# A change to a kernel

A Trainium2 kernel in raw Bass. Each change is traced through the code before it is run; then its result is given, and at the end why.

## The inputs

From the reference program:

~~~python
kernel_name = 'mk_gnn_preln_d1_gnn_r64_f679d0'
~~~

The reference program's inputs, by name, type and shape:

~~~text
x: float32 [100000, 128]
src: int32 [50000]
dst: int32 [50000]
edge_attr_16: float32 [50000, 16]
edge_type_2: int32 [50000]
L0_gnn_W1: float32 [146, 128]
L0_gnn_b1: float32 [128]
L0_gnn_W2: float32 [128, 128]
L0_gnn_b2: float32 [128]
L0_gnn_Ws: float32 [128, 128]
L0_gnn_bs: float32 [128]
L0_gnn_gamma: float32 [128]
L0_gnn_beta: float32 [128]
~~~

## The kernel

This version passes the check below. Parts that the changes do not touch are left out, as marked.

~~~python
from contextlib import ExitStack
import numpy as np
import concourse.bass as bass
from concourse import mybir
P = 128
D = 128
N = 100000
E = 50000
EF = 16
TYPES = 2
G = 4
BLK = G * P
EB = -(-E // BLK)
ET = EB * G
EP = EB * BLK
NB = -(-N // BLK)
NP = NB * BLK
PAIR = 2 * P
PAIRS = NP // PAIR
ROW = D + 4
DST = D
QL = 32
QH = -(-PAIRS // QL)
PAIR_BITS, QL_BITS = 8, 5
# ... lines 25 to 40 stand in the diff
        self.turn, self.slot = turn, slot
    @property
    def n(self):
        return self.turn * U + self.slot
    def back(self, k):
        return Step(self.turn + (self.slot - k) // U, (self.slot - k) % U)
    def use(self, ring):
# ... lines 48 to 67 stand in the diff
    ctx = ExitStack()
    with ctx:
        def sb(name, shape, dt=f32):
            return ctx.enter_context(nc.sbuf_tensor(name, shape, dt))
        def pb(name, shape, dt=f32):
            return ctx.enter_context(nc.psum_tensor(name, shape, dt))
        def sem(name):
            return ctx.enter_context(nc.semaphore(name))
        cst = sb("cst", [P, C_END])
        ident = cst[:, C_ID:C_ID + P]
        slot_of = cst[:, C_SLOT:C_SLOT + PAIR]
        tri = cst[:, C_TRI:C_TRI + P]
        w1_x = sb("w1_x", [D, D])
        w1_e = sb("w1_e", [TYPES + EF, D])
# ... lines 82 to 85 left out
        bs_bc = sb("bs_bc", [P, BLK])
        gamma_bc = sb("gamma_bc", [P, D])
        beta_bc = sb("beta_bc", [P, D])
        pick_rows = sb("pick_rows", [P, P], bf16)
        bs_parts = sb("bs_parts", [P, BLK], bf16)
        bs_hi = sb("bs_hi", [P, BLK], bf16)
        bs_rest = sb("bs_rest", [P, BLK])
        src_sb = sb("src_sb", [P, ET], i32)
        dst_sb = sb("dst_sb", [P, ET], i32)
        next_sb = sb("next_sb", [P, ET], i32)
        dst_f = sb("dst_f", [P, ET])
        next_f = sb("next_f", [P, ET])
        q_int = sb("q_int", [P, 2, ET], i32)
# ... lines 99 to 104 stand in the diff
        upto = sb("upto", [QH, QL])
        total = sb("total", [QH, 2])
        offset = sb("offset", [QH, 2])
        is_sorted = sb("is_sorted", [QH, 2])
        tab_f = sb("tab_f", [QH, QL, 2])
        tab_i = sb("tab_i", [QH, QL, 2], i32)
        table = sb("table", [1, QH * QL * 2], i32)
# ... lines 112 to 121 stand in the diff
        xn = sb("xn", [P, 2, G, D])
        hT = sb("hT", [D, 2, BLK])
# ... lines 124 to 149 stand in the diff
        s_x = [sem(f"x_loaded{i}") for i in range(U)]
        s_win = [sem(f"windows_loaded{i}") for i in range(R)]
        s_winx = [sem(f"extra_windows_loaded{i}") for i in range(4)]
        s_out = [sem(f"out_stored{i}") for i in range(R)]
        s_set = sem("setup_chain")
        s_passed = sem("waits_passed")
# ... lines 156 to 162 stand in the diff
        e_idx = sem("edge_indices")
        e_stats = sem("edge_stats")
        e_mom = sem("edge_moments")
# ... lines 166 to 182 stand in the diff
        n_sel = sem("node_sel")
        n_xb = sem("node_x_beta")
        n_u = sem("node_u")
        n_r = sem("node_r")
        n_stats2 = sem("node_stats2")
# ... lines 188 to 194 stand in the diff
        def extra_slot(s, q):
            return 2 * (s.slot % 2) + q
        def wait_ahead(eng, semaphore, value):
            eng.wait_ge(semaphore, value)
            eng.sem_inc(s_passed, 1)
        def load_table(eng, s):
            row = table[0:1, bass.ds(s.n * 4, 4)]
            _, v = nc.values_load_multi_w_load_instructions(
                row, engines=[eng.engine], min_val=0, max_val=EP,
                skip_runtime_bounds_check_because="the table's entries are at most EP by its construction")
            return v
        block = ctx.enter_context(nc.Block())
        @block.sync
        def _(sp):
            sp.dma_start(src_sb[:, :], src).then_inc(s_idx, 16)
# ... lines 210 to 215 stand in the diff
            sp.dma_start(w2_sb[:, :], w2).then_inc(s_w, 16)
            sp.dma_start(b1_col[:, :], b1).then_inc(s_w, 16)
            sp.dma_start(b2_bc[:, :], b2.partition_broadcast(P)).then_inc(s_w, 16)
            sp.dma_start(ws_sb[:, :], ws).then_inc(s_w, 16)
# ... lines 220 to 233 stand in the diff
                    sp.dma_start(msg_store[bass.ds(m.n, 1), :, :, :].rearrange("a p g r -> (a p) g r"),
                                 msg[:, m.slot % R, :, :]).then_inc(s_mst[m.slot % R], 16)
            run_blocks(sp, EB, 3, edge_step)
# ... lines 237 to 242 stand in the diff
            sp.wait_ge(s_tab, 16)
            sp.wait_ge(s_pad, 16)
            for i in range(R):
                sp.wait_ge(s_mst[i], 16 * len(range(i, EB, R)))
# ... lines 247 to 249 left out
            def node_step(s):
                if s.exists(NB):
# ... lines 252 to 266 stand in the diff
                        es = extra_slot(e, q)
                        with sp.If(v[2 * q + 1] > 0):
                            with sp.Fori(0, v[2 * q + 1]) as c:
                                sp.wait_ge(x_used[es], sp.snap(doubles[es]) + 1)
                                first = nc.s_assert_within(
                                    v[2 * q] + P + c * (2 * P), 0, EP,
                                    skip_runtime_bounds_check_because="windows past the first start before EP")
                                sp.dma_start(win_x[:, es, :, :],
# ... lines 275 to 286 stand in the diff
        def _(pool):
            nc.gpsimd.memset(pad_rows[:, :, :], -1.0).then_inc(s_fill, 1)
            pool.wait_ge(s_idx, 16)
            def edge_step(s):
                free = s.back(U)
                if free.exists(EB):
                    pool.wait_ge(e_norm, free.n + 1)
                nc.gpsimd.tensor_copy(idx[:, s.slot, :], src_sb[:, bass.ds(s.n * G, G)]).then_inc(e_idx, 1)
                wait_ahead(pool, e_idx, s.n + 1)
                for g in range(G):
                    pool.indirect_dma_start(
                        out=xg[:, s.slot, g, :], out_offset=None, in_=x,
                        in_offset=bass.IndirectOffsetOnAxis(ap=idx[:, s.slot, g:g + 1], axis=0),
                    ).then_inc(s_gather[s.slot], 16)
# ... lines 301 to 338 stand in the diff
                    if h.back(2).exists(NB):
                        act.wait_ge(n_u, h.back(2).n + 1)
# ... lines 341 to 358 stand in the diff
            def link(ins):
                chain[0] += 1
                ins.then_inc(s_set, 1)
                dve.wait_ge(s_set, chain[0])
            nc.vector.memset(msg[:, :, :, :], 0.0)
            link(nc.vector.memset(ones[:, :], 1.0))
            dve.wait_ge(s_w, 160)
            dve.wait_ge(s_cst, 16)
            nc.vector.tensor_copy(pick_rows[:, :], cst[:, C_ROWS:C_ROWS + P])
            link(nc.vector.tensor_copy(bs_hi[:, :], bs_bc[:, :]))
            nc.vector.tensor_copy(bs_parts[0:32, :], bs_hi[0:32, :])
            link(nc.vector.tensor_tensor(bs_rest[:, :], bs_bc[:, :], bs_hi[:, :], ALU.subtract))
            link(nc.vector.tensor_copy(bs_hi[:, :], bs_rest[:, :]))
            nc.vector.tensor_copy(bs_parts[32:64, :], bs_hi[32:64, :])
# ... lines 373 to 378 stand in the diff
                                    ALU.bitwise_and)
            nc.vector.tensor_copy(dst_f[:, :], dst_sb[:, :])
            link(nc.vector.tensor_copy(next_f[:, :], next_sb[:, :]))
            nc.vector.tensor_copy(q_f[:, :, :], q_int[:, :, :])
            link(nc.vector.tensor_tensor(next_f[:, :], next_f[:, :], dst_f[:, :], ALU.is_lt))
            nc.vector.tensor_reduce(falls[:, 0:1], next_f[:, :], axis=AX.X, op=ALU.add)
            nc.vector.tensor_reduce(falls[:, 1:2], next_f[:, :], axis=AX.X, op=ALU.add)
            for hot, k, n in ((hot_h, 0, QH), (hot_l, 1, QL)):
                last = nc.vector.tensor_tensor(hot[:, :, :], q_f[:, k, :].unsqueeze(2).to_broadcast([P, ET, n]),
                                               cst[:, C_QL:C_QL + n].unsqueeze(1).to_broadcast([P, ET, n]), ALU.is_equal)
            last.then_inc(s_hot, 1)
            def edge_step(s):
                if s.exists(EB):
                    dve.wait_ge(s_gather[s.slot], (s.turn + 1) * (16 * G))
                    for g in range(G):
                        last = nc.vector.bn_stats(stats[:, s.slot % 2, g, :], xg[:, s.slot, g, :])
                    last.then_inc(e_stats, 1)
# ... lines 396 to 422 stand in the diff
                        dve.wait_ge(s_mst[m.slot % R], m.use(R) * 16)
                    nc.vector.tensor_copy(msg[:, m.slot % R, :, DST], dst_f[:, bass.ds(m.n * G, G)])
# ... lines 425 to 439 stand in the diff
            link(nc.vector.tensor_scalar(tab_f[:, :, 1], count[:, :], total[:, 0:1], float(P - 1), ALU.max, ALU.add))
            link(nc.vector.tensor_copy(tab_i[:, :, :], tab_f[:, :, :]))
            nc.vector.tensor_scalar(tab_i[:, :, 1], tab_i[:, :, 1], 8, None, ALU.arith_shift_right).then_inc(s_tabi, 1)
            dve.wait_ge(s_tab, 16)
# ... lines 444 to 493 stand in the diff
                            with dve.Fori(0, v[2 * q + 1]):
                                done = dve.snap(doubles[es])
# ... lines 496 to 547 stand in the diff
                    if s.back(2).exists(EB):
                        pe.wait_ge(e_h, s.back(2).n + 1)
# ... lines 550 to 559 stand in the diff
                    pe.wait_ge(e_h, z.n + 1)
                    nc.tensor.matmul(ps_z[z.slot % 2][:, :], w1_x[:, :], hT[:, z.slot % 2, :], start=False, stop=True)\
                      .then_inc(e_z, 1)
                m = s.back(2)
                if m.exists(EB):
                    pe.wait_ge(e_t, m.n + 1)
                    if m.back(2).exists(EB):
                        pe.wait_ge(e_msg, m.back(2).n + 1)
                    for g in range(G):
                        last = nc.tensor.matmul(ps_m[m.slot % 2][:, g * D:(g + 1) * D],
# ... lines 570 to 577 stand in the diff
            for reg in doubles:
                pe.reg_mov(reg, 0)
            for i in range(4):
                pe.sem_inc(x_used[i], 1)
            def node_step(s):
                if s.exists(NB):
                    pe.wait_ge(n_norm, s.n + 1)
                    if s.back(2).exists(NB):
                        pe.wait_ge(n_h, s.back(2).n + 1)
                    else:
                        pe.wait_ge(e_h, EB)
                    for g in range(G):
                        last = nc.tensor.transpose(ps_t[s.slot % 2][:, g * P:(g + 1) * P], xn[:, s.slot % 2, g, :], ident)
                    last.then_inc(n_tr, 1)
                u = s.back(1)
                if u.exists(NB):
                    v = load_table(pe, u)
                    ps_u = ps_m[u.slot % 2]
                    if u.back(2).exists(NB):
                        pe.wait_ge(n_r, u.back(2).n + 1)
                    else:
                        pe.wait_ge(e_msg, EB)
# ... lines 600 to 604 left out
                    for q in range(2):
                        es = extra_slot(u, q)
                        with pe.If(v[2 * q + 1] > 0):
                            with pe.Fori(0, v[2 * q + 1]) as c:
                                pe.wait_ge(x_sel[es], pe.snap(doubles[es]) + 1)
                                for w in range(2):
                                    for k in range(2):
                                        g = 2 * q + k
                                        last = nc.tensor.matmul(ps_u[:, g * D:(g + 1) * D],
                                                                sel_x[:, es, w, k * P:(k + 1) * P], win_x[:, es, w, 0:D],
                                                                start=False, stop=False)
                                last.then_inc(x_used[es], 1)
                                pe.reg_add(doubles[es], doubles[es], 1)
                    pe.wait_ge(n_sel, u.n + 1)
                    for q in range(2):
                        for k in range(2):
                            g = 2 * q + k
                            last = nc.tensor.matmul(ps_u[:, g * D:(g + 1) * D], sel[:, u.slot % 2, q, k * P:(k + 1) * P],
                                                    win[:, u.slot % R, q, 0:D], start=False, stop=(g == G - 1))
                    last.then_inc(n_u, 1)
            run_blocks(pe, NB, 1, node_step)
def kernel(x, src, dst, edge_attr_16, edge_type_2, L0_gnn_W1, L0_gnn_b1, L0_gnn_W2, L0_gnn_b2, L0_gnn_Ws, L0_gnn_bs,
# ... lines 627 to 629 left out
    def padded(a, rows, fill=0):
        a = np.asarray(a)
        whole = np.full((rows,) + a.shape[1:], fill, a.dtype)
# ... lines 633 to 639 stand in the diff
    consts[:, C_SLOT:C_SLOT + PAIR] = np.arange(PAIR).reshape(P, 2).T.reshape(1, PAIR)
    consts[:, C_BASE:C_BASE + PAIRS] = -np.arange(0, NP, PAIR)
# ... lines 642 to 652 stand in the diff
    arrays = {f"in_{k}": np.ascontiguousarray(a) for k, a in arrays.items()}
    nc = bacc.Bacc("TRN2", target_bir_lowering=False, num_devices=1)
    args = [nc.dram_tensor(k, a.shape, mybir.dt.from_np(a.dtype), kind="ExternalInput").ap() for k, a in arrays.items()]
    out = nc.dram_tensor("out", (NP, D), mybir.dt.float32, kind="ExternalOutput").ap()
    build(nc, *args, out)
    result = run_bass_kernel_spmd(nc, [arrays], core_ids=[0])
    return result.results[0]["out"][:N]
~~~

## The check

Each version is built for the chip and then run in the instruction-level simulator with its race detector on. The run must end, and the outputs must be finite and agree with the reference within bounds. A version can fail by a data race, a semaphore race, a deadlock, NaN or inf, wrong values, a read of memory that it has not written, or a refusal by the build. The simulator fills memory that was never written with NaN and refuses most reads of bytes that still belong to an earlier tile.

## Change 1, to the kernel above

~~~diff
--- before.py
+++ after.py
@@ -25,16 +25,19 @@
 EPS = 1e-5
 U = 8
 R = 4
-PEEL = 1
+DVE_TILES = 3
 C_ID = 0
 C_SLOT = C_ID + P
 C_BASE = C_SLOT + PAIR
 C_QL = C_BASE + PAIRS
 C_TRI = C_QL + QL
 C_ROWS = C_TRI + P
-C_TYPE = C_ROWS + P
-C_EPS = C_TYPE + 1
-C_END = C_EPS + 1
+C_EPS = C_ROWS + P
+C_DIAG = C_EPS + 1
+C_FOLD = C_DIAG + G * QL
+C_END = C_FOLD + QH
+SEG = ET // G
+assert NB == 2 * EB and SEG <= P and G * QH <= P
 assert 1 << PAIR_BITS == PAIR and 1 << QL_BITS == QL and QH <= P
 class Step:
     def __init__(self, turn, slot):
@@ -48,20 +51,21 @@
         return self.turn * (U // ring) + self.slot // ring
     def exists(self, total):
         return not isinstance(self.turn, int) or 0 <= self.n < total
-def run_blocks(eng, total, lag, step):
+def run_blocks(eng, total, lag, step, peel=1):
     turns = total // U
-    for n in range(PEEL * U):
+    for n in range(peel * U):
         step(Step(n // U, n % U))
-    with eng.Fori(PEEL, turns) as turn:
+    with eng.Fori(peel, turns) as turn:
         for slot in range(U):
             step(Step(turn, slot))
     for n in range(turns * U, total + lag):
         step(Step(n // U, n % U))
-def build(nc, x, src, dst, dst_next, type_rows, ef_rows, w1, b1, w2, b2, ws, bs, gamma, beta, consts, out):
+def build(nc, x, src, dst, dst_next, types, ef_rows, w1, b1, w2, b2, ws, bs, gamma, beta, consts, out):
     f32, bf16, i32 = mybir.dt.float32, mybir.dt.bfloat16, mybir.dt.int32
     ALU, ACT = mybir.AluOpType, mybir.ActivationFunctionType
     AX = mybir.AxisListType
     messages = nc.dram_tensor("messages", (EP + 2 * P, ROW), f32, kind="Internal").ap()
+    hot_types = nc.dram_tensor("hot_types", (TYPES, ET, P), f32, kind="Internal").ap()
     msg_store = messages[0:EP, :].rearrange("(p b g) r -> b p g r", p=P, g=G)
     x_rows = x.rearrange("(b q p k) d -> b p q (k d)", q=2, p=P, k=2)
     out_rows = out.rearrange("(b q p k) d -> b p q (k d)", q=2, p=P, k=2)
@@ -99,6 +103,10 @@
         q_f = sb("q_f", [P, 2, ET])
         hot_h = sb("hot_h", [P, ET, QH], bf16)
         hot_l = sb("hot_l", [P, ET, QL], bf16)
+        type_sb = sb("type_sb", [P, ET], i32)
+        type_hot = sb("type_hot", [P, TYPES, ET])
+        type_turned = sb("type_turned", [SEG, TYPES, G * P])
+        counts = sb("counts", [G * QH, G * QL])
         falls = sb("falls", [P, 2])
         ones = sb("ones", [P, P])
         count = sb("count", [QH, QL])
@@ -112,10 +120,15 @@
         pad_rows = sb("pad_rows", [P, 2, ROW])
         xg = sb("xg", [P, U, G, D])
         idx = sb("idx", [P, U, G], i32)
-        ty = sb("ty", [TYPES, R, BLK], i32)
         ez = sb("ez", [TYPES + EF, R, BLK])
         msg = sb("msg", [P, R, G, ROW])
         stats = sb("stats", [P, 2, G, 6])
+        shift = sb("shift", [P, 2, G])
+        x_stats = sb("x_stats", [P, 2, 2 * G, 6])
+        x_moments = sb("x_moments", [P, 2, 2 * G, 2])
+        x_mv = sb("x_mv", [P, NB * G, 2])
+        x_rstd = sb("x_rstd", [P, NB * G])
+        x_shift = sb("x_shift", [P, NB * G])
         moments = sb("moments", [P, R, G, 2])
         std = sb("std", [P, R, G])
         rstd = sb("rstd", [P, 2, G])
@@ -124,26 +137,31 @@
         tT = sb("tT", [D, 2, BLK])
         xb = sb("xb", [P, U, G, D])
         win = sb("win", [P, R, 2, ROW])
+        rel = sb("rel", [P, R, 2])
         sel = sb("sel", [P, 2, 2, PAIR])
         win_x = sb("win_x", [P, 4, 2, ROW])
         sel_x = sb("sel_x", [P, 4, 2, PAIR])
-        r = sb("r", [P, R, G, D])
+        r = sb("r", [P, U, G, D])
         stats2 = sb("stats2", [P, 2, G, 6])
         moments2 = sb("moments2", [P, R, G, 2])
         std2 = sb("std2", [P, R, G])
-        rstd2 = sb("rstd2", [P, 2, G])
+        rstd2 = sb("rstd2", [P, R, G])
+        shift2 = sb("shift2", [P, R, G])
         y = sb("y", [P, R, G, D])
         ps_t = [pb(f"ps_t{i}", [D, BLK]) for i in range(2)]
         ps_z = [pb(f"ps_z{i}", [D, BLK]) for i in range(2)]
         ps_m = [pb(f"ps_m{i}", [P, BLK]) for i in range(2)]
         ps_q = pb("ps_q", [QH, BLK])
+        ps_h = pb("ps_h", [G * QH, G * QL])
         s_idx = sem("src_loaded")
         s_lists = sem("dst_loaded")
         s_cst = sem("consts_loaded")
         s_w = sem("weights_loaded")
         s_gather = [sem(f"gathered{i}") for i in range(U)]
         s_ez = [sem(f"edge_feats_loaded{i}") for i in range(R)]
-        s_ty = [sem(f"types_loaded{i}") for i in range(R)]
+        s_types = sem("types_list_loaded")
+        s_turned = sem("types_turned_stored")
+        s_xa = [sem(f"x_loaded_for_stats{i}") for i in range(U)]
         s_mst = [sem(f"messages_stored{i}") for i in range(R)]
         s_pad = sem("pad_rows_stored")
         s_tab = sem("table_ready")
@@ -156,7 +174,13 @@
         s_fill = sem("fills_done")
         s_bias = sem("bias_parts_ready")
         s_hot = sem("one_hots_ready")
+        s_thot = sem("types_hot")
+        s_ttr = sem("types_transposed")
+        s_tcp = sem("types_turned")
         s_hist = sem("histogram_ready")
+        s_folded = sem("histogram_masked")
+        s_xstd = sem("x_std_ready")
+        s_xnorm = sem("x_rstd_and_shift_ready")
         s_tot = sem("totals_ready")
         s_off = sem("offsets_ready")
         s_tabi = sem("table_computed")
@@ -166,17 +190,16 @@
         e_std = sem("edge_std")
         e_rstd = sem("edge_rstd")
         e_norm = sem("edge_normed")
-        e_type = sem("edge_types_hot")
+        x_st = sem("x_block_stats")
+        x_mo = sem("x_block_moments")
+        x_kept = sem("x_block_moments_kept")
+        e_rinv = sem("edge_inverse_std")
         e_tr = sem("edge_transposed")
         e_h = sem("edge_hT")
         e_z = sem("edge_z")
         e_t = sem("edge_tT")
         e_m = sem("edge_m")
         e_msg = sem("edge_msg")
-        n_stats = sem("node_stats")
-        n_mom = sem("node_moments")
-        n_std = sem("node_std")
-        n_rstd = sem("node_rstd")
         n_norm = sem("node_normed")
         n_tr = sem("node_transposed")
         n_h = sem("node_hT")
@@ -188,7 +211,10 @@
         n_mom2 = sem("node_moments2")
         n_std2 = sem("node_std2")
         n_rstd2 = sem("node_rstd2")
-        n_cen = sem("node_centred")
+        n_fac2 = sem("node_rstd2_shift2")
+        n_ln = [sem(f"node_normalised{i}") for i in range(2)]
+        n_gam = sem("node_times_gamma")
+        n_rel = sem("node_rel")
         n_y = sem("node_y")
         x_sel = [sem(f"extra_sel{i}") for i in range(4)]
         x_used = [sem(f"extra_used{i}") for i in range(4)]
@@ -210,6 +236,7 @@
             sp.dma_start(dst_sb[:, :], dst).then_inc(s_lists, 16)
             sp.dma_start(next_sb[:, :], dst_next).then_inc(s_lists, 16)
             sp.dma_start(cst[:, :], consts).then_inc(s_cst, 16)
+            sp.dma_start(type_sb[:, :], types).then_inc(s_types, 16)
             sp.dma_start(w1_x[:, :], w1[0:D, :]).then_inc(s_w, 16)
             sp.dma_start(w1_e[0:TYPES, :], w1[D + EF:D + EF + TYPES, :]).then_inc(s_w, 16)
             sp.dma_start(w1_e[TYPES:TYPES + EF, :], w1[D:D + EF, :]).then_inc(s_w, 16)
@@ -220,14 +247,26 @@
             sp.dma_start(bs_bc[:, :], bs.partition_broadcast(P)).then_inc(s_w, 16)
             sp.dma_start(gamma_bc[:, :], gamma.partition_broadcast(P)).then_inc(s_w, 16)
             sp.dma_start(beta_bc[:, :], beta.partition_broadcast(P)).then_inc(s_w, 16)
+            sp.wait_ge(s_tcp, 1)
+            for k in range(TYPES):
+                sp.dma_start(hot_types[k].rearrange("(c t) p -> t c p", c=G),
+                             type_turned[:, k, :].rearrange("t (c p) -> t c p", c=G)).then_inc(s_turned, 16)
+            sp.wait_ge(s_turned, 16 * TYPES)
+            def load_x(ring, slot, n):
+                sp.dma_start(xb[:, slot, :, :].rearrange("p (q k) d -> p q (k d)", q=2),
+                             x_rows[bass.ds(n, 1), :, :, :].rearrange("a p q f -> (a p) q f")).then_inc(ring[slot], 16)
             def edge_step(s):
                 if s.exists(EB):
                     if s.back(R).exists(EB):
                         sp.wait_ge(e_z, s.back(R).n + 1)
-                    sp.dma_start(ty[:, s.slot % R, :], type_rows[bass.ds(s.n, 1), :, :].rearrange("a t e -> (a t) e"))\
-                      .then_inc(s_ty[s.slot % R], 16)
+                    sp.dma_start(ez[0:TYPES, s.slot % R, :].rearrange("k (t p) -> k t p", t=G),
+                                 hot_types[:, bass.ds(s.n * G, G), :]).then_inc(s_ez[s.slot % R], 16)
                     sp.dma_start(ez[TYPES:, s.slot % R, :], ef_rows[bass.ds(s.n, 1), :, :].rearrange("a t e -> (a t) e"))\
                       .then_inc(s_ez[s.slot % R], 16)
+                    if s.back(R).exists(EB):
+                        sp.wait_ge(x_mo, s.back(R).n + 1)
+                    for i in range(2):
+                        load_x(s_xa, (2 * s.slot + i) % U, s.n * 2 + i)
                 m = s.back(3)
                 if m.exists(EB):
                     sp.wait_ge(e_msg, m.n + 1)
@@ -237,6 +276,9 @@
             sp.wait_ge(s_fill, 1)
             sp.dma_start(messages[EP:EP + 2 * P, :].rearrange("(p k) r -> p k r", k=2), pad_rows[:, :, :])\
               .then_inc(s_pad, 16)
+            sp.wait_ge(x_mo, EB)
+            for n in range(U):
+                load_x(s_x, n, n)
             sp.wait_ge(s_tabi, 1)
             sp.dma_start(table[:, :].rearrange("o (a b) -> o a b", a=QH), tab_i[:, :, :].rearrange("a b c -> a (b c)"))\
               .then_inc(s_tab, 16)
@@ -252,15 +294,14 @@
                     free = s.back(U)
                     if free.exists(NB):
                         sp.wait_ge(n_y, free.n + 1)
-                    sp.dma_start(xb[:, s.slot, :, :].rearrange("p (q k) d -> p q (k d)", q=2),
-                                 x_rows[bass.ds(s.n, 1), :, :, :].rearrange("a p q f -> (a p) q f")).then_inc(s_x[s.slot], 16)
+                        load_x(s_x, s.slot, s.n)
                     v = load_table(sp, s)
                     if s.back(R).exists(NB):
                         sp.wait_ge(n_u, s.back(R).n + 1)
                     for q in range(2):
                         sp.dma_start(win[:, s.slot % R, q, :], messages[bass.ds(v[2 * q], P), :])\
                           .then_inc(s_win[s.slot % R], 16)
-                e = s.back(3)
+                e = s.back(2)
                 if e.exists(NB):
                     v = load_table(sp, e)
                     for q in range(2):
@@ -275,12 +316,12 @@
                                              messages[bass.ds(first, 2 * P), :]
                                              .rearrange("(k p) r -> p k r", k=2)).then_inc(s_winx[es], 16)
                                 sp.reg_add(doubles[es], doubles[es], 1)
-                o = s.back(6)
+                o = s.back(8)
                 if o.exists(NB):
                     sp.wait_ge(n_y, o.n + 1)
                     sp.dma_start(out_rows[bass.ds(o.n, 1), :, :, :].rearrange("a p q f -> (a p) q f"),
                                  y[:, o.slot % R, :, :].rearrange("p (q k) d -> p q (k d)", q=2)).then_inc(s_out[o.slot % R], 16)
-            run_blocks(sp, NB, 6, node_step)
+            run_blocks(sp, NB, 8, node_step)
             for i in range(R):
                 sp.wait_ge(s_out[i], 16 * len(range(i, NB, R)))
         @block.gpsimd
@@ -301,38 +342,77 @@
             run_blocks(pool, EB, 0, edge_step)
             pool.wait_ge(s_w, 160)
             def node_step(s):
-                pool.wait_ge(n_norm, s.n + 1)
-                nc.gpsimd.tensor_tensor(xb[:, s.slot, :, :], xb[:, s.slot, :, :],
-                                        beta_bc[:, :].unsqueeze(1).to_broadcast([P, G, D]), ALU.add).then_inc(n_xb, 1)
-            run_blocks(pool, NB, 0, node_step)
+                if s.exists(NB):
+                    pool.wait_ge(s_win[s.slot % R], (s.use(R) + 1) * 32)
+                    if s.back(R).exists(NB):
+                        pool.wait_ge(n_sel, s.back(R).n + 1)
+                    nc.gpsimd.tensor_tensor(rel[:, s.slot % R, :], win[:, s.slot % R, :, DST],
+                                            cst[:, bass.ds(s.n * 2 + C_BASE, 2)], ALU.add).then_inc(n_rel, 1)
+                b = s.back(1)
+                if b.exists(NB):
+                    pool.wait_ge(n_norm, b.n + 1)
+                    nc.gpsimd.tensor_tensor(xb[:, b.slot, :, :], xb[:, b.slot, :, :],
+                                            beta_bc[:, :].unsqueeze(1).to_broadcast([P, G, D]), ALU.add)\
+                      .then_inc(n_xb, 1)
+                o = s.back(5)
+                if o.exists(NB):
+                    for sem_ in n_ln:
+                        pool.wait_ge(sem_, o.n + 1)
+                    nc.gpsimd.tensor_tensor(r[:, o.slot, :, :], r[:, o.slot, :, :],
+                                            gamma_bc[:, :].unsqueeze(1).to_broadcast([P, G, D]), ALU.mult)\
+                      .then_inc(n_gam, 1)
+            run_blocks(pool, NB, 5, node_step)
         @block.scalar
         def _(act):
             act.wait_ge(s_w, 160)
             act.wait_ge(s_cst, 16)
             def standard_deviation(to, of):
                 return nc.scalar.activation(to, of, ACT.Sqrt, bias=cst[:, C_EPS:C_EPS + 1])
+            def normalise(to, of, scale, shift_):
+                return nc.scalar.activation(to, of, ACT.Identity, bias=shift_, scale=scale)
             def edge_step(s):
                 if s.exists(EB):
                     act.wait_ge(e_mom, s.n + 1)
+                    if s.back(R).exists(EB):
+                        act.wait_ge(e_rstd, s.back(R).n + 1)
                     standard_deviation(std[:, s.slot % R, :], moments[:, s.slot % R, :, 1]).then_inc(e_std, 1)
-                h = s.back(1)
+                n = s.back(1)
+                if n.exists(EB):
+                    act.wait_ge(e_rstd, n.n + 1)
+                    if n.back(2).exists(EB):
+                        act.wait_ge(e_tr, n.back(2).n + 1)
+                    for g in range(G):
+                        last = normalise(xn[:, n.slot % 2, g, :], xg[:, n.slot, g, :], rstd[:, n.slot % 2, g:g + 1],
+                                         shift[:, n.slot % 2, g:g + 1])
+                    last.then_inc(e_norm, 1)
+                h = s.back(2)
                 if h.exists(EB):
                     act.wait_ge(e_tr, h.n + 1)
                     if h.back(2).exists(EB):
                         act.wait_ge(e_z, h.back(2).n + 1)
                     nc.scalar.activation(hT[:, h.slot % 2, :], ps_t[h.slot % 2][:, :], ACT.Relu).then_inc(e_h, 1)
-                z = s.back(2)
+                z = s.back(3)
                 if z.exists(EB):
                     act.wait_ge(e_z, z.n + 1)
                     if z.back(2).exists(EB):
                         act.wait_ge(e_m, z.back(2).n + 1)
                     nc.scalar.activation(tT[:, z.slot % 2, :], ps_z[z.slot % 2][:, :], ACT.Relu, bias=b1_col[:, 0:1])\
                       .then_inc(e_t, 1)
-            run_blocks(act, EB, 2, edge_step)
+            run_blocks(act, EB, 3, edge_step)
+            act.wait_ge(x_kept, EB)
+            standard_deviation(x_rstd[:, :], x_mv[:, :, 1]).then_inc(s_xstd, 1)
+            act.wait_ge(s_xnorm, 1)
             def node_step(s):
                 if s.exists(NB):
-                    act.wait_ge(n_mom, s.n + 1)
-                    standard_deviation(std[:, s.slot % R, :], moments[:, s.slot % R, :, 1]).then_inc(n_std, 1)
+                    act.wait_ge(s_x[s.slot], (s.turn + 1) * 16)
+                    if s.back(2).exists(NB):
+                        act.wait_ge(n_tr, s.back(2).n + 1)
+                    else:
+                        act.wait_ge(e_tr, EB)
+                    for g in range(G):
+                        last = normalise(xn[:, s.slot % 2, g, :], xb[:, s.slot, g, :], x_rstd[:, bass.ds(s.n * G + g, 1)],
+                                         x_shift[:, bass.ds(s.n * G + g, 1)])
+                    last.then_inc(n_norm, 1)
                 h = s.back(1)
                 if h.exists(NB):
                     act.wait_ge(n_tr, h.n + 1)
@@ -341,18 +421,27 @@
                     else:
                         act.wait_ge(e_z, EB)
                     nc.scalar.activation(hT[:, h.slot % 2, :], ps_t[h.slot % 2][:, :], ACT.Relu).then_inc(n_h, 1)
+                u = s.back(2)
+                if u.exists(NB):
+                    act.wait_ge(n_u, u.n + 1)
+                    if u.back(U).exists(NB):
+                        act.wait_ge(n_y, u.back(U).n + 1)
+                    nc.scalar.activation(r[:, u.slot, :, :].rearrange("p g d -> p (g d)"), ps_m[u.slot % 2][:, :],
+                                         ACT.Relu).then_inc(n_r, 1)
                 f = s.back(3)
                 if f.exists(NB):
                     act.wait_ge(n_mom2, f.n + 1)
+                    if f.back(R).exists(NB):
+                        act.wait_ge(n_rstd2, f.back(R).n + 1)
                     standard_deviation(std2[:, f.slot % R, :], moments2[:, f.slot % R, :, 1]).then_inc(n_std2, 1)
-                u = s.back(2)
-                if u.exists(NB):
-                    act.wait_ge(n_u, u.n + 1)
-                    if u.back(R).exists(NB):
-                        act.wait_ge(n_y, u.back(R).n + 1)
-                    nc.scalar.activation(r[:, u.slot % R, :, :].rearrange("p g d -> p (g d)"), ps_m[u.slot % 2][:, :],
-                                         ACT.Relu).then_inc(n_r, 1)
-            run_blocks(act, NB, 3, node_step)
+                o = s.back(4)
+                if o.exists(NB):
+                    act.wait_ge(n_fac2, o.n + 1)
+                    for g in range(DVE_TILES, G):
+                        last = normalise(r[:, o.slot, g, :], r[:, o.slot, g, :], rstd2[:, o.slot % R, g:g + 1],
+                                         shift2[:, o.slot % R, g:g + 1])
+                    last.then_inc(n_ln[1], 1)
+            run_blocks(act, NB, 4, node_step, peel=2)
         @block.vector
         def _(dve):
             chain = [0]
@@ -373,6 +462,14 @@
             link(nc.vector.tensor_tensor(bs_rest[:, :], bs_rest[:, :], bs_hi[:, :], ALU.subtract))
             nc.vector.tensor_copy(bs_parts[64:96, :], bs_rest[64:96, :])
             nc.vector.tensor_copy(bs_parts[96:128, :], bs_rest[96:128, :]).then_inc(s_bias, 1)
+            dve.wait_ge(s_types, 16)
+            for k in range(TYPES):
+                last = nc.vector.tensor_scalar(type_hot[:, k, :], type_sb[:, :], float(k), None, ALU.is_equal)
+            last.then_inc(s_thot, 1)
+            dve.wait_ge(s_ttr, 1)
+            for k in range(TYPES):
+                last = nc.vector.tensor_copy(type_turned[:, k, :], ps_z[k][0:SEG, :])
+            last.then_inc(s_tcp, 1)
             dve.wait_ge(s_lists, 32)
             nc.vector.tensor_scalar(q_int[:, 0, :], dst_sb[:, :], PAIR_BITS + QL_BITS, None, ALU.arith_shift_right)
             nc.vector.tensor_scalar(q_int[:, 1, :], dst_sb[:, :], PAIR_BITS, QL - 1, ALU.arith_shift_right,
@@ -396,27 +493,26 @@
                 n = s.back(1)
                 if n.exists(EB):
                     if n.back(2).exists(EB):
-                        dve.wait_ge(e_tr, n.back(2).n + 1)
+                        dve.wait_ge(e_norm, n.back(2).n + 1)
                     dve.wait_ge(e_std, n.n + 1)
-                    nc.vector.reciprocal(rstd[:, n.slot % 2, :], std[:, n.slot % R, :]).then_inc(e_rstd, 1)
+                    nc.vector.reciprocal(rstd[:, n.slot % 2, :], std[:, n.slot % R, :]).then_inc(e_rinv, 1)
                 if s.exists(EB):
                     wait_ahead(dve, e_stats, s.n + 1)
                     for g in range(G):
                         last = nc.vector.bn_aggr(moments[:, s.slot % R, g, :], stats[:, s.slot % 2, g, :])
                     last.then_inc(e_mom, 1)
                 if n.exists(EB):
-                    dve.wait_ge(e_rstd, n.n + 1)
-                    for g in range(G):
-                        last = nc.vector.tensor_scalar(xn[:, n.slot % 2, g, :], xg[:, n.slot, g, :],
-                                                       moments[:, n.slot % R, g, 0:1], rstd[:, n.slot % 2, g:g + 1],
-                                                       ALU.subtract, ALU.mult)
-                    last.then_inc(e_norm, 1)
-                    dve.wait_ge(s_ty[n.slot % R], (n.use(R) + 1) * 16)
-                    if n.back(R).exists(EB):
-                        dve.wait_ge(e_z, n.back(R).n + 1)
-                    nc.vector.tensor_scalar(ez[0:TYPES, n.slot % R, :], ty[:, n.slot % R, :], type_id[:, 0:1], None,
-                                            ALU.is_equal).then_inc(e_type, 1)
-                m = s.back(4)
+                    dve.wait_ge(e_rinv, n.n + 1)
+                    nc.vector.scalar_tensor_tensor(shift[:, n.slot % 2, :], moments[:, n.slot % R, :, 0], -1.0,
+                                                   rstd[:, n.slot % 2, :], ALU.mult, ALU.mult).then_inc(e_rstd, 1)
+                if s.exists(EB):
+                    for i in range(2):
+                        slot = (2 * s.slot + i) % U
+                        dve.wait_ge(s_xa[slot], (s.turn * 2 + ((2 * s.slot + i) // U + 1)) * 16)
+                        for g in range(G):
+                            last = nc.vector.bn_stats(x_stats[:, s.slot % 2, i * G + g, :], xb[:, slot, g, :])
+                    last.then_inc(x_st, 1)
+                m = s.back(5)
                 if m.exists(EB):
                     dve.wait_ge(e_m, m.n + 1)
                     if m.back(R).exists(EB):
@@ -425,15 +521,33 @@
                     nc.vector.tensor_tensor(msg[:, m.slot % R, :, 0:D],
                                             ps_m[m.slot % 2][:, :].rearrange("p (g d) -> p g d", g=G),
                                             b2_bc[:, :].unsqueeze(1).to_broadcast([P, G, D]), ALU.add).then_inc(e_msg, 1)
-            type_id = cst[0:TYPES, C_TYPE:C_TYPE + 1]
-            run_blocks(dve, EB, 4, edge_step)
+                if s.exists(EB):
+                    wait_ahead(dve, x_st, s.n + 1)
+                    for g in range(2 * G):
+                        last = nc.vector.bn_aggr(x_moments[:, s.slot % 2, g, :], x_stats[:, s.slot % 2, g, :])
+                    last.then_inc(x_mo, 1)
+                k = s.back(1)
+                if k.exists(EB):
+                    dve.wait_ge(x_mo, k.n + 1)
+                    nc.vector.tensor_copy(x_mv[:, bass.ds(k.n * 2 * G, 2 * G), :], x_moments[:, k.slot % 2, :, :])\
+                      .then_inc(x_kept, 1)
+            run_blocks(dve, EB, 5, edge_step)
+            dve.wait_ge(x_kept, EB)
+            dve.wait_ge(s_xstd, 1)
+            link(nc.vector.reciprocal(x_rstd[:, :], x_rstd[:, :]))
+            nc.vector.scalar_tensor_tensor(x_shift[:, :], x_mv[:, :, 0], -1.0, x_rstd[:, :], ALU.mult, ALU.mult)\
+              .then_inc(s_xnorm, 1)
             dve.wait_ge(s_hist, 1)
-            nc.vector.tensor_copy(count[:, :], ps_q[:, 0:QL])
-            link(nc.vector.tensor_scalar(is_sorted[:, :], ps_q[:, QL:QL + 2], 1.0, None, ALU.is_equal))
+            nc.vector.tensor_tensor(counts[:, :], ps_h[:, :], cst[0:G * QH, C_DIAG:C_DIAG + G * QL], ALU.mult)\
+              .then_inc(s_folded, 1)
+            dve.wait_ge(s_hist, 2)
+            nc.vector.tensor_reduce(count[:, :], ps_q[:, 0:G * QL].rearrange("a (t b) -> a b t", t=G), axis=AX.X,
+                                    op=ALU.add)
+            link(nc.vector.tensor_scalar(is_sorted[:, :], ps_q[:, G * QL:G * QL + 2], 1.0, None, ALU.is_equal))
             link(nc.vector.tensor_tensor_scan(upto[:, :], ones[0:QH, 0:QL], count[:, :], 0.0, ALU.mult, ALU.add))
             nc.vector.tensor_copy(total[:, :], upto[:, QL - 1:QL].to_broadcast([QH, 2])).then_inc(s_tot, 1)
             dve.wait_ge(s_off, 1)
-            link(nc.vector.tensor_copy(offset[:, :], ps_q[:, QL + 2:QL + 4]))
+            link(nc.vector.tensor_copy(offset[:, :], ps_q[:, G * QL + 2:G * QL + 4]))
             link(nc.vector.tensor_tensor(upto[:, :], upto[:, :], count[:, :], ALU.subtract))
             nc.vector.tensor_scalar(tab_f[:, :, 0], upto[:, :], offset[:, 0:1], is_sorted[:, 0:1], ALU.add, ALU.mult)
             link(nc.vector.tensor_scalar(total[:, :], is_sorted[:, :], -float(EP), float(EP), ALU.mult, ALU.add))
@@ -444,50 +558,41 @@
             doubles = [dve.alloc_register(f"dve_doubles{i}") for i in range(4)]
             for reg in doubles:
                 dve.reg_mov(reg, 0)
-            def select(s, q, to, window):
+            def select_extra(s, q, to, window):
                 return nc.vector.tensor_scalar(to, slot_of, window[:, DST:DST + 1],
                                                cst[:, bass.ds(s.n * 2 + C_BASE + q, 1)], ALU.subtract, ALU.is_equal)
             def node_step(s):
-                if s.exists(NB):
-                    dve.wait_ge(s_x[s.slot], (s.turn + 1) * 16)
-                    for g in range(G):
-                        last = nc.vector.bn_stats(stats[:, s.slot % 2, g, :], xb[:, s.slot, g, :])
-                    last.then_inc(n_stats, 1)
-                n = s.back(1)
-                if n.exists(NB):
-                    if n.back(2).exists(NB):
-                        dve.wait_ge(n_tr, n.back(2).n + 1)
-                    else:
-                        dve.wait_ge(e_tr, EB)
-                    dve.wait_ge(n_std, n.n + 1)
-                    nc.vector.reciprocal(rstd[:, n.slot % 2, :], std[:, n.slot % R, :]).then_inc(n_rstd, 1)
-                if s.exists(NB):
-                    wait_ahead(dve, n_stats, s.n + 1)
-                    for g in range(G):
-                        last = nc.vector.bn_aggr(moments[:, s.slot % R, g, :], stats[:, s.slot % 2, g, :])
-                    last.then_inc(n_mom, 1)
-                if n.exists(NB):
-                    dve.wait_ge(n_rstd, n.n + 1)
-                    for g in range(G):
-                        last = nc.vector.tensor_scalar(xn[:, n.slot % 2, g, :], xb[:, n.slot, g, :],
-                                                       moments[:, n.slot % R, g, 0:1], rstd[:, n.slot % 2, g:g + 1],
-                                                       ALU.subtract, ALU.mult)
-                    last.then_inc(n_norm, 1)
                 f = s.back(3)
                 if f.exists(NB):
                     dve.wait_ge(n_r, f.n + 1)
                     for g in range(G):
-                        last = nc.vector.bn_stats(stats2[:, f.slot % 2, g, :], r[:, f.slot % R, g, :])
+                        last = nc.vector.bn_stats(stats2[:, f.slot % 2, g, :], r[:, f.slot, g, :])
                     last.then_inc(n_stats2, 1)
-                w = s.back(2)
+                o = s.back(4)
+                if o.exists(NB):
+                    dve.wait_ge(n_std2, o.n + 1)
+                    if o.back(R).exists(NB):
+                        dve.wait_ge(n_gam, o.back(R).n + 1)
+                    nc.vector.reciprocal(rstd2[:, o.slot % R, :], std2[:, o.slot % R, :]).then_inc(n_rstd2, 1)
+                if f.exists(NB):
+                    wait_ahead(dve, n_stats2, f.n + 1)
+                    for g in range(G):
+                        last = nc.vector.bn_aggr(moments2[:, f.slot % R, g, :], stats2[:, f.slot % 2, g, :])
+                    last.then_inc(n_mom2, 1)
+                if o.exists(NB):
+                    dve.wait_ge(n_rstd2, o.n + 1)
+                    nc.vector.scalar_tensor_tensor(shift2[:, o.slot % R, :], moments2[:, o.slot % R, :, 0], -1.0,
+                                                   rstd2[:, o.slot % R, :], ALU.mult, ALU.mult).then_inc(n_fac2, 1)
+                w = s.back(1)
                 if w.exists(NB):
-                    v = load_table(dve, w)
-                    dve.wait_ge(s_win[w.slot % R], (w.use(R) + 1) * 32)
+                    dve.wait_ge(n_rel, w.n + 1)
                     if w.back(2).exists(NB):
                         dve.wait_ge(n_u, w.back(2).n + 1)
                     for q in range(2):
-                        last = select(w, q, sel[:, w.slot % 2, q, :], win[:, w.slot % R, q, :])
+                        last = nc.vector.tensor_scalar(sel[:, w.slot % 2, q, :], slot_of, rel[:, w.slot % R, q:q + 1],
+                                                       None, ALU.is_equal)
                     last.then_inc(n_sel, 1)
+                    v = load_table(dve, w)
                     for q in range(2):
                         es = extra_slot(w, q)
                         with dve.If(v[2 * q + 1] > 0):
@@ -496,52 +601,36 @@
                                 dve.wait_ge(s_winx[es], (done + 1) * 16)
                                 dve.wait_ge(x_used[es], done + 1)
                                 for i in range(2):
-                                    last = select(w, q, sel_x[:, es, i, :], win_x[:, es, i, :])
+                                    last = select_extra(w, q, sel_x[:, es, i, :], win_x[:, es, i, :])
                                 last.then_inc(x_sel[es], 1)
                                 dve.reg_add(doubles[es], doubles[es], 1)
-                if f.exists(NB):
-                    wait_ahead(dve, n_stats2, f.n + 1)
-                    for g in range(G):
-                        last = nc.vector.bn_aggr(moments2[:, f.slot % R, g, :], stats2[:, f.slot % 2, g, :])
-                    last.then_inc(n_mom2, 1)
-                o = s.back(4)
                 if o.exists(NB):
-                    if o.back(2).exists(NB):
-                        dve.wait_ge(n_y, o.back(2).n + 1)
-                    dve.wait_ge(n_std2, o.n + 1)
-                    nc.vector.reciprocal(rstd2[:, o.slot % 2, :], std2[:, o.slot % R, :]).then_inc(n_rstd2, 1)
-                    for g in range(G):
-                        last = nc.vector.scalar_tensor_tensor(r[:, o.slot % R, g, :], r[:, o.slot % R, g, :],
-                                                              moments2[:, o.slot % R, g, 0:1], gamma_bc[:, :],
-                                                              ALU.subtract, ALU.mult)
-                    last.then_inc(n_cen, 1)
-                    dve.wait_ge(n_xb, o.n + 1)
-                    if o.back(R).exists(NB):
-                        dve.wait_ge(s_out[o.slot % R], o.use(R) * 16)
-                    dve.wait_ge(n_rstd2, o.n + 1)
-                    dve.wait_ge(n_cen, o.n + 1)
-                    for g in range(G):
-                        last = nc.vector.scalar_tensor_tensor(y[:, o.slot % R, g, :], r[:, o.slot % R, g, :],
-                                                              rstd2[:, o.slot % 2, g:g + 1], xb[:, o.slot, g, :], ALU.mult, ALU.add)
-                    last.then_inc(n_y, 1)
-            run_blocks(dve, NB, 4, node_step)
+                    dve.wait_ge(n_fac2, o.n + 1)
+                    for g in range(DVE_TILES):
+                        last = nc.vector.tensor_scalar(r[:, o.slot, g, :], r[:, o.slot, g, :],
+                                                       rstd2[:, o.slot % R, g:g + 1], shift2[:, o.slot % R, g:g + 1],
+                                                       ALU.mult, ALU.add)
+                    last.then_inc(n_ln[0], 1)
+                y_ = s.back(6)
+                if y_.exists(NB):
+                    dve.wait_ge(n_gam, y_.n + 1)
+                    dve.wait_ge(n_xb, y_.n + 1)
+                    if y_.back(R).exists(NB):
+                        dve.wait_ge(s_out[y_.slot % R], y_.use(R) * 16)
+                    nc.vector.tensor_tensor(y[:, y_.slot % R, :, :], r[:, y_.slot, :, :], xb[:, y_.slot, :, :], ALU.add)\
+                      .then_inc(n_y, 1)
+            run_blocks(dve, NB, 6, node_step)
         @block.tensor
         def _(pe):
+            pe.wait_ge(s_cst, 16)
+            pe.wait_ge(s_thot, 1)
+            for k in range(TYPES):
+                for c in range(G):
+                    last = nc.tensor.transpose(ps_z[k][0:SEG, c * P:(c + 1) * P], type_hot[:, k, c * SEG:(c + 1) * SEG],
+                                               ident)
+            last.then_inc(s_ttr, 1)
+            pe.wait_ge(s_w, 160)
             pe.wait_ge(s_hot, 1)
-            HU = 4
-            hist = ps_q[:, 0:QL]
-            for t in range(HU):
-                nc.tensor.matmul(hist, hot_h[:, t, :], hot_l[:, t, :], start=(t == 0), stop=False)
-            with pe.Fori(1, ET // HU - 1) as i:
-                for t in range(HU):
-                    nc.tensor.matmul(hist, hot_h[:, bass.ds(i * HU + t, 1), :].rearrange("p a b -> p (a b)"),
-                                     hot_l[:, bass.ds(i * HU + t, 1), :].rearrange("p a b -> p (a b)"),
-                                     start=False, stop=False)
-            for t in range(ET - HU, ET):
-                nc.tensor.matmul(hist, hot_h[:, t, :], hot_l[:, t, :], start=False, stop=(t == ET - 1))
-            nc.tensor.matmul(ps_q[:, QL:QL + 2], ones[:, 0:QH], falls[:, :], start=True, stop=True).then_inc(s_hist, 1)
-            pe.wait_ge(s_w, 160)
-            pe.wait_ge(s_cst, 16)
             def edge_step(s):
                 if s.exists(EB):
                     pe.wait_ge(e_norm, s.n + 1)
@@ -550,10 +639,13 @@
                     for g in range(G):
                         last = nc.tensor.transpose(ps_t[s.slot % 2][:, g * P:(g + 1) * P], xn[:, s.slot % 2, g, :], ident)
                     last.then_inc(e_tr, 1)
+                    whole = isinstance(s.turn, int)
+                    nc.tensor.matmul(ps_h[:, :], hot_h[:, bass.ds(s.n * G, G), :].rearrange("p t a -> p (t a)"),
+                                     hot_l[:, bass.ds(s.n * G, G), :].rearrange("p t a -> p (t a)"),
+                                     start=(whole and s.n == 0), stop=(whole and s.n == EB - 1))
                 z = s.back(1)
                 if z.exists(EB):
-                    pe.wait_ge(e_type, z.n + 1)
-                    pe.wait_ge(s_ez[z.slot % R], (z.use(R) + 1) * 16)
+                    pe.wait_ge(s_ez[z.slot % R], (z.use(R) + 1) * 32)
                     if z.back(2).exists(EB):
                         pe.wait_ge(e_t, z.back(2).n + 1)
                     nc.tensor.matmul(ps_z[z.slot % 2][:, :], w1_e[:, :], ez[:, z.slot % R, :], start=True, stop=False)
@@ -570,8 +662,13 @@
                                                 tT[:, m.slot % 2, g * P:(g + 1) * P], w2_sb[:, :], start=True, stop=True)
                     last.then_inc(e_m, 1)
             run_blocks(pe, EB, 2, edge_step)
+            nc.tensor.matmul(ps_q[:, G * QL:G * QL + 2], ones[:, 0:QH], falls[:, :], start=True, stop=True)\
+              .then_inc(s_hist, 1)
+            pe.wait_ge(s_folded, 1)
+            nc.tensor.matmul(ps_q[:, 0:G * QL], cst[0:G * QH, C_FOLD:C_FOLD + QH], counts[:, :], start=True, stop=True)\
+              .then_inc(s_hist, 1)
             pe.wait_ge(s_tot, 1)
-            nc.tensor.matmul(ps_q[:, QL + 2:QL + 4], tri[0:QH, 0:QH], total[:, :], start=True, stop=True).then_inc(s_off, 1)
+            nc.tensor.matmul(ps_q[:, G * QL + 2:G * QL + 4], tri[0:QH, 0:QH], total[:, :], start=True, stop=True).then_inc(s_off, 1)
             pe.wait_ge(s_bias, 1)
             pe.wait_ge(s_tab, 16)
             doubles = [pe.alloc_register(f"pe_doubles{i}") for i in range(4)]
@@ -633,7 +730,6 @@
         whole[:len(a)] = a
         return whole
     dst_all = padded(dst, EP + 1, -1)
-    types = padded(edge_type_2, EP).reshape(P, EB, G).transpose(1, 2, 0).reshape(EB, 1, BLK)
     feats = padded(edge_attr_16, EP).reshape(P, EB, G, EF).transpose(1, 3, 2, 0).reshape(EB, EF, BLK)
     consts = np.zeros((P, C_END), np.float32)
     consts[:, C_ID:C_ID + P] = np.eye(P)
@@ -642,11 +738,12 @@
     consts[:, C_QL:C_QL + QL] = np.arange(QL)
     consts[:, C_TRI:C_TRI + P] = np.triu(np.ones((P, P)), 1)
     consts[[0, 32, 64], C_ROWS:C_ROWS + P] = 1.0
-    consts[:, C_TYPE] = np.arange(P)
     consts[:, C_EPS] = EPS
+    consts[:G * QH, C_DIAG:C_DIAG + G * QL] = np.kron(np.eye(G), np.ones((QH, QL)))
+    consts[:G * QH, C_FOLD:C_FOLD + QH] = np.tile(np.eye(QH), (G, 1))
     arrays = {
         "x": padded(x, NP), "src": padded(src, EP).reshape(P, ET), "dst": dst_all[:EP].reshape(P, ET),
-        "dst_next": dst_all[1:].reshape(P, ET), "types": np.repeat(types, TYPES, axis=1), "feats": feats,
+        "dst_next": dst_all[1:].reshape(P, ET), "types": padded(edge_type_2, EP).reshape(P, ET), "feats": feats,
         "w1": L0_gnn_W1, "b1": np.asarray(L0_gnn_b1).reshape(D, 1), "w2": L0_gnn_W2, "b2": L0_gnn_b2, "ws": L0_gnn_Ws,
         "bs": np.tile(np.asarray(L0_gnn_bs), G), "gamma": L0_gnn_gamma, "beta": L0_gnn_beta, "consts": consts,
     }
~~~

### Trace

1. The diff, in order.
   - Constants: `PEEL` gives way to a `peel` argument; `C_TYPE` goes; `C_DIAG`, `C_FOLD`, `SEG` and an assert come in.
   - DRAM: new Internal `hot_types`.
   - SBUF: `ty` goes; `type_sb`, `type_hot`, `type_turned`, `counts`, `shift`, `x_stats`, `x_moments`, `x_mv`, `x_rstd`, `x_shift`, `rel`, `shift2` come; `r` grows to U slots.
   - PSUM: new `ps_h`.
   - Semaphores: `s_xa`, `s_types`, `s_turned`, `s_thot`, `s_ttr`, `s_tcp`, `s_folded`, `x_st`, `x_mo`, `x_kept`, `e_rinv`, `n_fac2`, `n_ln`, `n_gam`, `n_rel` and others.
   - SP: stores turned types, loads one-hots into `ez`, loads two x blocks per edge step, reorders node loads.
   - Pool: computes `rel`, the beta add and the gamma product.
   - ACT: normalises edges and nodes.
   - DVE: x statistics move into the edge loop; the message block moves from `s.back(4)` to `s.back(5)`.
   - PE: type transposes, histogram inside the edge loop, fold matmul.
   - Host: constants and types layout.

2. Sizes. EB = 98, ET = 392, NB = 196, PAIRS = 392, QH = 13, SEG = 98. The assert holds: 196 = 2·98, 98 ≤ 128, 4·13 = 52 ≤ 128. PSUM holds six 2 KiB tensors of 512 fp32 columns, `ps_q` with 512 more, and `ps_h` with 128 columns: eight banks, which the Trainium skill gives as the whole of a partition. SBUF comes to roughly 199,000 bytes per partition against about 212,992 usable, so it is not close to the limit.

3. Types path. Does `hot_types` get the right bytes before it is read? The transpose puts `type_hot[p, k, c*98+t]` at `ps_z[k][t, c*128+p]`. DVE copies it after `s_ttr`, and SP stores it under "(c t) p -> t c p" after `s_tcp`. `sp.wait_ge(s_turned, 16 * TYPES)` waits for both stores, 32. Block n then reads rows 4n to 4n+3, giving column t·128+p, the order of `feats`. The first z matmul into `ps_z` waits for `s_ez` at 32, and that load follows `s_tcp`, so the copy has finished reading the bank. This closes.

4. `s_ez` counts. Two DMAs of 16 per use; PE waits `(z.use(R) + 1) * 32`. The next use of a slot is issued only after `e_z` of four steps back, so the 32 cannot be met by a later transfer. This closes too.

5. Slots for x statistics. Edge step n loads blocks 2n and 2n+1 in slots `(2 * s.slot + i) % U`. Step 0 uses slots 0, 1; step 3 uses 6, 7; step 4 uses 0, 1 again. DVE's wait is `(s.turn * 2 + ((2 * s.slot + i) // U + 1)) * 16`: step 0 wants 16 on `s_xa[0]`, step 4 wants (0 + 1 + 1)·16 = 32, step 8 wants (2 + 0 + 1)·16 = 48. The last step, n = 97 (turn 12, slot 1), uses slots 2 and 3 and wants 25·16 = 400, their 25th load. Each is the right count. The reload waits `x_mo` of four steps back, and that aggregation follows the `x_st` wait, so reads of `xb` are over.

6. Reuse of `x_moments`. Could `bn_aggr` of step s+2 overwrite what the copy into `x_mv` at step s+1 still reads? Before that `bn_aggr`, DVE runs `wait_ahead(dve, e_stats, ...)` and `wait_ahead(dve, x_st, ...)` for instructions issued after the copy. The skill's PSUM page calls VectorE's queue strict FIFO, and those waits stand between the copy and the overwrite. Nothing is found here.

7. Progress between SP and DVE. The new x loads make every DVE edge step depend on the same-numbered SP edge step, while DVE's message block is now one step later. Can SP reach the load that DVE needs? SP's tail is unchanged:
   `m = s.back(3)`, `if m.exists(EB): sp.wait_ge(e_msg, m.n + 1)`.
   At SP Step(0, 0), (0, 1) and (0, 2), `back(3)` is negative, so nothing is waited for there. At Step(0, 3), the loads for step 3 (blocks 6 and 7, slots 6 and 7) are issued first; then m.n = 0 and SP waits for `e_msg` ≥ 1.

8. Where does `e_msg` become 1? Its only increment is in DVE's `m = s.back(5)` block, so message 0 belongs to DVE Step(0, 5). In Step(0, 4), `back(5)` gives n = −1 and the block is skipped.

9. What does DVE need to pass Step(0, 4)? It reaches
   `dve.wait_ge(s_xa[slot], (s.turn * 2 + ((2 * s.slot + i) // U + 1)) * 16)` with slot 0 and i = 0, hence 32. By then SP steps 0 to 3 have loaded blocks 0 to 7, one per slot, so `s_xa[0]` stands at 16. The second load of slot 0 is block 8, issued by SP Step(0, 4), after the wait of step 7 in SP's program. The only other `load_x` calls, in the node phase, use `s_x`, not `s_xa`.

10. Can anything break the ring? SP stands at `e_msg` ≥ 1; that comes from DVE step 5; DVE stands at step 4 for `s_xa[0]` ≥ 32; that comes from SP step 4. The SP block is one instruction stream, and its wait precedes the next `dma_start`. No other engine increments `s_xa` or `e_msg`. PE and ACT can finish message 0 as far as `e_m`, but turning it into `e_msg` needs the DVE step. In the earlier code, the DVE step that carried message 0 was Step(0, 4), and its SP-fed waits were for `s_ty` of block 3, already loaded by SP step 3; that slack is gone. The ring closes on every schedule.

11. The remaining places, briefly. `shift` and `rstd` are guarded by `e_norm` of two steps back, `std` by `e_rstd` of four back, `xn` by `e_tr`. `ps_h` accumulates with start only at n = 0, and no other group uses its bank. The fold matmul waits `s_folded`; `ps_q` columns 0–127, 128–129 and 130–131 are disjoint single-matmul groups. `r` is reused after `n_y` of eight back. Pool's new operands are SBUF only, consistent with the skill's rule that GpSimd cannot touch PSUM. None of these fails before step 10.

12. Weighing. The types path, slot counts and normalisation split hold as traced. The lag of five in DVE against SP's lag of three, with DVE now needing SP's x loads for its own step, forms a certain cycle at SP step 3 and DVE step 4, early in the peeled first turn. The run is expected to stop there before any output is stored.

Verdict before the run: it deadlocks (chance of passing: 3 in 100).

### Result

The version deadlocked.

~~~text
DeadlockException: Deadlock detected!
simulate(): machine quiescent with 13 timeline(s) still parked — deadlock:
  Core 0: DVE waits for SP, SP waits for DVE.
  The program has branches, so an instruction said to be still to come may never run.
  Core 0: DVE is stuck at I-4329 (BNStats, kernel.py:513): x_loaded_for_stats0 (Sem118) is 16 and must be >= 32. SP I-93 (DMACopy, kernel.py:256) would add 16, but comes 3 instructions after I-88, where SP is stuck; 3 more instructions would add to it.
  Core 0: SP is stuck at I-88 (DMACopy, kernel.py:273): edge_msg (Sem182) is 0 and must be >= 1. DVE I-4378 (TensorTensor, kernel.py:521) would add 1, but comes 39 instructions after I-4329, where DVE is stuck; 
~~~

## Trying a fix

Steps 7 to 10 found it: `edge_msg` at 0 is the wait behind SP's `s.back(3)`, and `x_loaded_for_stats0` at 16 against 32 is DVE's Step(0, 4). Lag 4 would still demand the next DVE step; SP's store needs DVE's lag, 5.

~~~diff
--- before.py
+++ after.py
@@ -268,10 +268,10 @@
                     for i in range(2):
                         load_x(s_xa, (2 * s.slot + i) % U, s.n * 2 + i)
-                m = s.back(3)
+                m = s.back(5)
                 if m.exists(EB):
                     sp.wait_ge(e_msg, m.n + 1)
                     sp.dma_start(msg_store[bass.ds(m.n, 1), :, :, :].rearrange("a p g r -> (a p) g r"),
                                  msg[:, m.slot % R, :, :]).then_inc(s_mst[m.slot % R], 16)
-            run_blocks(sp, EB, 3, edge_step)
+            run_blocks(sp, EB, 5, edge_step)
             sp.wait_ge(s_fill, 1)
             sp.dma_start(messages[EP:EP + 2 * P, :].rearrange("(p k) r -> p k r", k=2), pad_rows[:, :, :])\
~~~

SP step s then waits for message s - 5, made in DVE step s, whose x blocks SP has just requested. DVE's reuse of a `msg` slot needs message s - 9, stored in SP step s - 4, so four slots suffice. The tail runs to step 102 and stores all 98 messages. The main risk is a fault in the node phase that the early deadlock hid; its lags, recounted, appear consistent. Chance of passing: 85 in 100.

The patched version passed the check.

The run confirms that the ring is gone and that no second fault lay behind it in the simulator; the patched version was not run on a chip. This is a cure: both lines set SP's lag, and neither drops a wait. Lag 5 is the smallest that serves with DVE's order as printed. Each message is stored two SP steps later, which leaves less slack before `msg` slots are reused. Moving DVE's message block ahead of its x waits, with SP's lag at 4, is another place, untested.

## Why change 1 failed

The deciding rule comes from the code: one engine's stream does not pass its own wait, so nothing placed behind that wait may be needed to satisfy it. Before the change, a DVE edge step asked SP only for `s_ty` of the block before its own step and, once `msg` slots were reused, for the store of a message from eight steps back; SP issues both ahead of its wait on the message of that DVE step. A chip would hang too, since the Trainium skill's hang-debugging page lists unsatisfiable semaphore waits as a cause.

The trace in hindsight. The forecast before the first run was right. Steps 7 to 10 decided it, and they hold, the comparison with the earlier code in step 10 included.

Step 2's "roughly 199,000 bytes" leans on SBUF declarations partly left out; the build got as far as simulation, so space did not refuse it. The patched version keeps the types path, the slot counts, `x_moments`, `ps_h` and the node phase as they were, so the doubts closed in steps 3 to 6 and 11 did not trip the check there.

To carry over. When a change makes a consumer need the producer engine's loads of the same step, or moves a result to a later step, compare the lags: list what the producer issues before its wait on that result, and check that the consumer needs nothing beyond it to reach the increment.
